# A change to a kernel

A Trainium2 kernel in raw Bass. Each change is traced through the code before it is run; then its result is given, and at the end why.

## The inputs

From the reference program:

~~~python
kernel_name = 'mk_gnn_resnorm_d1_gnn_r64_f66c49'
_drawn_inputs = setup_inputs
def setup_inputs(seed: int=0):
    np.random.seed(seed)
    _w = jnp.asarray
    def _rec_inputs():
        import jax
        import jax.numpy as jnp
        _gk = jax.random.key(seed)
        x = -0.000202 + 1 * jax.random.normal(jax.random.fold_in(_gk, 1), (100000, 128), jnp.float32)
        src = jax.random.randint(jax.random.fold_in(_gk, 2), (25000,), 0, 100000, jnp.int32)
        dst = jax.random.randint(jax.random.fold_in(_gk, 3), (25000,), 0, 100000, jnp.int32)
        _o = jnp.argsort(dst, stable=True)
        src = src[_o]
        dst = dst[_o]
        return (x, src, dst)
    x, src, dst = _rec_inputs()
    def _L0_gnn_setup():
        import jax, jax.numpy as jnp
        import numpy as np
        N_NODES = 50000
        N_EDGES = 12500
        H = 128
        T = 2
        key = jax.random.key(seed)
        ks = jax.random.split(key, 8)
        s = 0.05
        return {'h': jax.random.normal(ks[0], (N_NODES, H), jnp.float32), 'edges': jax.random.randint(ks[1], (N_EDGES, 2), 0, N_NODES, jnp.int64), 'W_msg': jax.random.normal(ks[2], (T, 2 * H, 2 * H), jnp.float32) * s, 'b_msg': jax.random.normal(ks[3], (T, 2 * H), jnp.float32) * s, 'W_ih': jax.random.normal(ks[4], (T, 3 * H, 2 * H), jnp.float32) * s, 'W_hh': jax.random.normal(ks[5], (T, 3 * H, H), jnp.float32) * s, 'b_ih': jax.random.normal(ks[6], (T, 3 * H), jnp.float32) * s, 'b_hh': jax.random.normal(ks[7], (T, 3 * H), jnp.float32) * s}
    _L0_gnn_all = _L0_gnn_setup()
    _L0_gnn_in = {k: v for k, v in _L0_gnn_all.items() if k in ('W_msg', 'b_msg', 'W_ih', 'W_hh', 'b_ih', 'b_hh')}
    del _L0_gnn_all
    return {'x': x, 'src': src, 'dst': dst, 'L0_gnn_W_msg': _L0_gnn_in['W_msg'], 'L0_gnn_b_msg': _L0_gnn_in['b_msg'], 'L0_gnn_W_ih': _L0_gnn_in['W_ih'], 'L0_gnn_W_hh': _L0_gnn_in['W_hh'], 'L0_gnn_b_ih': _L0_gnn_in['b_ih'], 'L0_gnn_b_hh': _L0_gnn_in['b_hh']}
def setup_inputs(seed=0):
    import zlib
    import numpy as np
    out = dict(_drawn_inputs(seed))
    spreads = {}
    factors = {'L0_gnn_b_msg': 6.613, 'L0_gnn_b_ih': 5.745, 'L0_gnn_b_hh': 8.0}
    for name, (base, spread) in spreads.items():
        noise = np.random.default_rng([zlib.crc32(name.encode()), seed]).standard_normal(out[name].shape)
        drawn = base * np.exp(spread * noise) if base else spread * noise
        out[name] = jnp.asarray(drawn.astype(out[name].dtype))
    for name, factor in factors.items():
        out[name] = (out[name] * factor).astype(out[name].dtype)
    return out
~~~

## The kernel

This version passes the check below. Parts that the changes do not touch are left out, as marked.

~~~python
from contextlib import ExitStack
import concourse.bass as bass
from concourse import mybir
P = 128
TILES = 4
SLOTS = P * TILES
# ... lines 7 to 13 stand in the diff
F32 = mybir.dt.float32
BF16 = mybir.dt.bfloat16
I32 = mybir.dt.int32
ALU = mybir.AluOpType
ACT = mybir.ActivationFunctionType
def build(nc, x, src, dst, W_msg, b_msg, W_ih, W_hh, b_ih, b_hh, out):
    N, H = x.shape
    E = src.shape[0]
    assert H == P and W_msg.shape[0] == 2
# ... lines 23 to 40 stand in the diff
        def sb(name, shape, dt=F32):
            return ctx.enter_context(nc.sbuf_tensor(name, shape, dt))
        def sem(name):
            return ctx.enter_context(nc.semaphore(name))
# ... lines 45 to 48 left out
        h_table = nc.dram_tensor("h_table", [N, P], F32, kind="Internal").ap()
        xd_spill = nc.dram_tensor("xd_spill", [NB, P, SLOTS], F32, kind="Internal").ap()
        rows_d = nc.dram_tensor("rows_d", [3, EP], BF16, kind="Internal").ap()
        deg_d = nc.dram_tensor("deg_d", [1, EP], F32, kind="Internal").ap()
# ... lines 53 to 58 stand in the diff
        hT = [sb(f"hT{k}", [P, SLOTS]) for k in range(2)]
        rz = [sb(f"rz{k}", [P, 2, 2 * P]) for k in range(2)]
# ... lines 61 to 67 left out
        stage = [sb(f"stage{k}", [P, 2 * TILES], I32) for k in range(RING)]
        stage_out = [sb(f"stage_out{k}", [P, TILES], I32) for k in range(WIDE)]
        WA = [sb(f"WA{t}", [P, 3 * P]) for t in range(2)]
        WD = [sb(f"WD{t}", [P, 3 * P]) for t in range(2)]
        WH = [sb(f"WH{t}", [P, 3 * P]) for t in range(2)]
        WB = [sb(f"WB{t}", [96, GATES], BF16) for t in range(2)]
        ident = sb("ident", [P, P])
        sel = sb("sel", [P, 3])
        eps_col = sb("eps_col", [P, 1])
        st = [sb(f"st{k}", [P, LN_ROWS, 6]) for k in range(2)]
        small = [sb(f"small{k}", [P, 8, LN_ROWS]) for k in range(2)]
        pad_idx = sb("pad_idx", [1, 2 * P], I32)
        psS = [ctx.enter_context(nc.psum_tensor(f"psS{k}", [P, SLOTS], F32)) for k in range(2)]
        psD = [ctx.enter_context(nc.psum_tensor(f"psD{k}", [P, SLOTS], F32)) for k in range(2)]
        psG = [ctx.enter_context(nc.psum_tensor(f"psG{k}", [P, 2, GATES], F32)) for k in range(2)]
# ... lines 83 to 86 left out
        def over_h1(cols, dt=F32):
# ... lines 88 to 129 left out
        staged = sem("staged")
# ... lines 131 to 133 left out
        carry_in = sem("carry_in")
        deg_ready = sem("deg_ready")
# ... lines 136 to 143 stand in the diff
                self.turned = sem(f"turned_{p}")
                self.scan_a = sem(f"scan_a_{p}")
# ... lines 146 to 150 left out
                self.npre_done = sem(f"npre_done_{p}")
                self.tanh_done = sem(f"tanh_done_{p}")
# ... lines 153 to 166 stand in the diff
        sct_staged = sem("sct_staged")
        scattered = sems("scattered", RING)
        staged2 = sem("staged2")
        xd_in = sems("xd_in", RING)
# ... lines 171 to 179 left out
        final_out = sems("final_out", WIDE)
        block = ctx.enter_context(nc.Block())
        def known(b):
# ... lines 183 to 204 stand in the diff
        def cols(b):
            return bass.ds(b * SLOTS, SLOTS)
# ... lines 207 to 210 left out
        def ln_p(s):
            return LN_TAIL_P if known(s) and s == LN_FULL else P
        @block.sync
        def _(sp):
# ... lines 215 to 250 left out
            def rows_load(R, b, u):
                k = u % RING
                if at_least(b, RING):
                    sp.wait_ge(R.gated, 2 * (b - RING) + 2)
                sp.dma_start(same[k][:, :], rows_d[0:1, cols(b)].broadcast_to([P, SLOTS]))\
                  .then_inc(R.rows_in[k], 16)
                for r in (1, 2):
                    sp.dma_start(degl[k][32 * (r - 1):32 * (r - 1) + 3, :],
# ... lines 259 to 271 stand in the diff
                sp.dma_start(lnbuf[k][0:ln_p(s)], ln_rows(x, s)).then_inc(ln_in[k], 16)
# ... lines 273 to 308 stand in the diff
                if at_least(b, RING):
                    sp.wait_ge(y_done, 2 * (b - RING) + 2)
                sp.dma_start(lnbuf[2][:, k * TILES:(k + 1) * TILES, :],
                             xd_spill[bass.ds(b, 1)].rearrange("a p (t f) -> (a p) t f", t=TILES))\
                  .then_inc(xd_in[k], 16)
# ... lines 314 to 321 stand in the diff
            nc.gpsimd.memset(pad_idx[:, P:2 * P], 0).then_inc(pad_set, 1)
# ... lines 323 to 326 left out
            nc.gpsimd.memset(eps_col[:, :], EPS).then_inc(consts, 1)
            def gather(buf, table, idx, k, done):
                for t in range(TILES):
                    nc.gpsimd.indirect_dma_start(
                        out=buf[:, t * P:(t + 1) * P], out_offset=None, in_=table,
                        in_offset=bass.IndirectOffsetOnAxis(ap=idx[:, k * TILES + t:k * TILES + t + 1], axis=0),
                    ).then_inc(done, 16)
            def scatter(table, buf, idx, t0, done):
                for t in range(TILES):
                    nc.gpsimd.indirect_dma_start(
                        out=table, out_offset=bass.IndirectOffsetOnAxis(ap=idx[:, t:t + 1], axis=0),
# ... lines 338 to 365 stand in the diff
                    wait_apart(pool, R2.turned, b - RING + 1)
                gather(srcbuf[u % RING], h_table, stage[u % RING], 0, R2.src_in[u % RING])
            def scatter_2(b, u):
                wait_apart(pool, out_staged, b + 1)
# ... lines 370 to 382 stand in the diff
                pool.wait_ge(final_out[u], (BODIES + (u == 0)) * 16 * TILES)
        @block.tensor
        def _(pe):
            pe.wait_ge(consts, 2)
            pe.wait_ge(idx_f, 1)
            for k, f in enumerate((f_idx[2], f_node, f_out)):
                for c in range(2):
                    last = nc.tensor.transpose(psG[k % 2][:, k // 2, c * P:(c + 1) * P], f[:, c * P:(c + 1) * P],
                                               ident[:, :])
            last.then_inc(idx_t, 1)
            pe.wait_ge(ends_ready, 1)
            pe.wait_ge(idx_ready, 1)
            for k, f in enumerate((f_local, f_head)):
                for c in range(2):
                    last = nc.tensor.matmul(psS[0][0:1, (2 * k + c) * P:(2 * k + c + 1) * P],
                                            f[:, c * P + P - 1:c * P + P], ident[:, :], start=True, stop=True)
            last.then_inc(ends_row, 1)
# ... lines 400 to 403 left out
            last.then_inc(carry_in, 1)
# ... lines 405 to 414 left out
            last.then_inc(w_t, 1)
            pe.wait_ge(w_tc, 1)
            pe.wait_ge(bm_ready, 1)
            for t in range(2):
# ... lines 419 to 424 left out
                for c in range(2):
                    last = nc.tensor.matmul(psG[t][0:96, 1, 0:3 * P], bm_rep[t][:, c, :], wihT[t][:, c, :],
                                            start=(c == 0), stop=(c == 1))
            last.then_inc(w_c, 1)
# ... lines 429 to 436 stand in the diff
                    nc.tensor.transpose(psS[v][:, t * P:(t + 1) * P], srcbuf[k][:, t * P:(t + 1) * P], ident[:, :])
                for t in range(TILES):
                    last = nc.tensor.transpose(psD[v][:, t * P:(t + 1) * P], dstbuf[k][:, t * P:(t + 1) * P],
                                               ident[:, :])
                last.then_inc(R.turned, 1)
            def gates(R, w, b, u, i):
# ... lines 443 to 449 stand in the diff
                        pe.wait_ge(R.npre_done, q - 1)
                    for t in range(2):
                        c = slice((2 * g + t) * P, (2 * g + t + 1) * P)
                        G = psG[g][:, t, :]
# ... lines 454 to 456 left out
                        last = nc.tensor.matmul(G[:, P:4 * P], hT[v][:, c], WH[w][:, :], start=False, stop=True)
                    last.then_inc(R.gated, 1)
# ... lines 459 to 469 stand in the diff
            for t in range(2):
                nc.scalar.activation(wihT[t][:, 0, :], psS[t][:, 0:3 * P], ACT.Copy)
                nc.scalar.activation(wihT[t][:, 1, :], psD[t][:, 0:3 * P], ACT.Copy)
                last = nc.scalar.activation(WH[t][:, :], psG[t][:, 0, 0:3 * P], ACT.Copy)
            last.then_inc(w_tc, 1)
            def evac(R, b, u):
                act.wait_ge(R.turned, b + 1)
                if at_least(b, 2):
                    act.wait_ge(R.gated, 2 * (b - 1))
                nc.scalar.activation(hT[u % 2][:, :], psD[u % 2][:, :], ACT.Copy).then_inc(R.hT_ready, 1)
            def sigmoids(R, b, g):
                q = 2 * b + g
                act.wait_ge(R.gated, q + 1)
                if at_least(b, 1):
                    act.wait_ge(R.updated, q - 1)
                nc.scalar.activation(rz[g][:, :, :], psG[g][:, :, P:3 * P], ACT.Sigmoid).then_inc(R.rz_ready, 1)
# ... lines 486 to 545 stand in the diff
                nc.scalar.activation(dstbuf[u % RING][:, :], h1[:, cols(b)], ACT.Copy)\
                  .then_inc(R2.dst_in[u % RING], 1)
            def f_sqrt(b, v):
                act.wait_ge(f_w, b + 1)
                nc.scalar.activation(small[v][:, 4, 0:TILES], small[v][:, 3, 0:TILES], ACT.Sqrt,
                                     bias=eps_col[:, :], scale=0.25).then_inc(f_sd, 1)
            def f_apply(b, u):
                act.wait_ge(f_coef, b + 1)
                y, v = y_rows(u), u % 2
                for t in range(TILES):
                    last = nc.scalar.activation(y[:, t, :], y[:, t, :], ACT.Identity,
# ... lines 557 to 563 stand in the diff
            def step_2(b, u, i):
                if at_least(b, 1):
# ... lines 566 to 572 left out
                if not known(b) or b + RING - 2 <= LAST and b >= 1:
                    load_h(b + RING - 2, u + RING - 2)
# ... lines 575 to 582 stand in the diff
            f_apply(LAST, 0)
        @block.vector
        def _(dve):
# ... lines 586 to 593 left out
            last = nc.vector.memset(ones_f, 1.0)
# ... lines 595 to 614 left out
            nc.vector.scalar_tensor_tensor(out=f_out, in0=f_same, scalar=SKIP, in1=f_node,
                                           op0=ALU.mult, op1=ALU.add).then_inc(idx_f, 1)
# ... lines 617 to 621 left out
            def stage_idx(b, u, ready, scat=False):
                d, a = (stage_out, slice(2, 3)) if scat else (stage, slice(0, 2))
                nc.vector.tensor_copy(d[u][:, :].rearrange("p (b k t) -> p b k t", b=1, t=TILES),
                                      idx_all[:, bass.ds(b, 1), a, :]).then_inc(ready, 1)
# ... lines 626 to 637 left out
            nc.vector.tensor_tensor_scan(carry[0:1, 1:2 * P + 1], ends[0:1, 2 * P:4 * P], ends[0:1, 0:2 * P], 0.0,
                                         ALU.mult, ALU.add).then_inc(carry_row, 1)
# ... lines 640 to 648 left out
            nc.vector.tensor_tensor(b_lo, f_deg, b_hi, ALU.subtract).then_inc(deg_ready, 1)
# ... lines 650 to 653 left out
            last.then_inc(bm_ready, 1)
# ... lines 655 to 657 left out
            for t in range(2):
# ... lines 659 to 677 left out
                last = nc.vector.scalar_tensor_tensor(out=WB[t][:, :], in0=part[t][2][0:96, :],
                                                      scalar=sel[0:96, 2:3], in1=pick[t][1][0:96, :],
                                                      op0=ALU.mult, op1=ALU.add)
# ... lines 681 to 687 stand in the diff
                if at_least(b, 1):
                    dve.wait_ge(R.scan_a, b)
                nc.vector.tensor_tensor_scan(aT[v][:, :], same[u % RING][:, :], psS[v][:, :],
                                             aT[1 - v][:, SLOTS - 1:SLOTS], ALU.mult, ALU.add).then_inc(R.scan_a, 1)
            def scan_dst(R, b, u):
                v = u % 2
                dve.wait_ge(R.hT_ready, b + 1)
                if R is R1:
                    if at_least(b, 1):
                        dve.wait_ge(R.scanned, b)
                    nc.vector.tensor_tensor_scan(dhT[v][:, :], same[u % RING][:, :], psD[v][:, :],
                                                 dhT[1 - v][:, SLOTS - 1:SLOTS], ALU.mult, ALU.add)\
                      .then_inc(R.scanned, 1)
                else:
                    nc.vector.tensor_tensor(dhT[v][:, :], deg_rep[u % RING], psD[v][:, :], ALU.mult)\
                      .then_inc(R.scanned, 1)
            def candidate(R, b, g):
                dve.wait_ge(R.rz_ready, 2 * b + g + 1)
                nc.vector.tensor_tensor(npre[g][:, :, :], rz[g][:, :, 0:P], psG[g][:, :, 3 * P:4 * P],
                                        ALU.mult).then_inc(R.rh_done, 1)
# ... lines 708 to 724 stand in the diff
                return h1[:, bass.ds(b * SLOTS + g * 2 * P, 2 * P)].rearrange("p (t f) -> p t f", t=2)
            def moments(v, n, rows, bn, total, w):
                S, T = small[v], st[v]
                dve.wait_ge(bn[0], bn[1])
                nc.vector.tensor_tensor(S[0:n, 0, 0:rows], T[0:n, 0:rows, 1], T[0:n, 0:rows, 4], ALU.add)
                nc.vector.tensor_tensor(S[0:n, 1, 0:rows], T[0:n, 0:rows, 1], T[0:n, 0:rows, 4], ALU.subtract)
                nc.vector.tensor_tensor(S[0:n, 2, 0:rows], T[0:n, 0:rows, 2], T[0:n, 0:rows, 5], ALU.add)\
                  .then_inc(total[0], 1)
                dve.wait_ge(total[0], 2 * total[1] - 1)
                nc.vector.tensor_tensor(S[0:n, 1, 0:rows], S[0:n, 1, 0:rows], S[0:n, 1, 0:rows], ALU.mult)\
                  .then_inc(total[0], 1)
# ... lines 736 to 816 stand in the diff
            for k in range(2):
# ... lines 818 to 829 stand in the diff
                nc.vector.tensor_tensor(y[:, 2 * g:2 * g + 2, :], hout[g][:, :, :],
                                        lnbuf[2][:, TILES * k + 2 * g:TILES * k + 2 * g + 2, :], ALU.add)\
                  .then_inc(y_done, 1)
            def y_stats(b, u, g):
                dve.wait_ge(y_done, 2 * b + g + 1)
                for t in (2 * g, 2 * g + 1):
                    last = nc.vector.bn_stats(st[u % 2][:, t, :], y_rows(u)[:, t, :])
                if g == 1:
                    last.then_inc(f_bn, 1)
# ... lines 839 to 841 left out
            def finish(b, v):
                S = small[v]
                dve.wait_ge(f_sd, b + 1)
                nc.vector.reciprocal(S[:, 5, 0:TILES], S[:, 4, 0:TILES]).then_inc(f_rs, 1)
                dve.wait_ge(f_rs, b + 1)
                nc.vector.scalar_tensor_tensor(out=S[:, 7, 0:TILES], in0=S[:, 0, 0:TILES], scalar=-0.5,
                                               in1=S[:, 5, 0:TILES], op0=ALU.mult, op1=ALU.mult).then_inc(f_coef, 1)
# ... lines 849 to 855 stand in the diff
                stage_idx(b, u, out_staged, scat=True)
                if more:
# ... lines 858 to 869 left out
                if at_least(b, 1):
                    finish(b - 1, (u - 1) % 2)
# ... lines 872 to 879 stand in the diff
            finish(LAST, 0)
# ... lines 881 to 896 left out
~~~

## The check

Each version is built for the chip and then run in the instruction-level simulator with its race detector on. The run must end, and the outputs must be finite and agree with the reference within bounds. A version can fail by a data race, a semaphore race, a deadlock, NaN or inf, wrong values, a read of memory that it has not written, or a refusal by the build. The simulator fills memory that was never written with NaN and refuses most reads of bytes that still belong to an earlier tile.

## Change 1, to the kernel above

~~~diff
--- before.py
+++ after.py
@@ -7,7 +7,7 @@
 RING = 4
 WIDE = 8
 LAG = 4
-APPLY_LAG = 7
+SCT_LAG = 2
 LN_ROWS = 16
 SKIP = float(1 << 20)
 EPS = 1e-5
@@ -23,18 +23,26 @@
     NB = -(-E // SLOTS)
     NT = NB * TILES
     EP = NB * SLOTS
-    BODIES = (NB - 1) // WIDE
-    assert NB == BODIES * WIDE + 1 and BODIES >= 4
     LAST = NB - 1
+    BODIES1 = LAST // RING
+    BODIES = LAST // WIDE
+    assert NB == BODIES1 * RING + 1 == BODIES * WIDE + 1
+    HALF = BODIES1 // 2
+    FIRST_B = HALF * RING
+    assert HALF >= 2 and BODIES1 - HALF >= 3 and SCT_LAG <= RING
     LN_FULL = N // (P * LN_ROWS)
     LN_TAIL_P = (N - LN_FULL * P * LN_ROWS) // LN_ROWS
     assert LN_TAIL_P * LN_ROWS + LN_FULL * P * LN_ROWS == N and 0 < LN_TAIL_P < P
-    LN_1A = 4 * BODIES
-    LN_BODIES = (LN_FULL - LN_1A) // 4
-    assert LN_1A + 4 * LN_BODIES == LN_FULL and LN_BODIES == BODIES
-    COPY = -(-N // (NB * 16)) * 16
-    COPY_LAST = N - COPY * LAST
-    assert 0 < COPY_LAST <= COPY
+    assert LN_FULL == 2 * (LAST - FIRST_B) == LAST
+    CHUNKS = 2 * FIRST_B
+    COPY = N // (CHUNKS * 16) * 16
+    COPY_REST = N - COPY * CHUNKS
+    assert 0 < COPY_REST < COPY and COPY_REST % 16 == 0
+    LN_STEPS = 14
+    assert LN_STEPS < LN_ROWS
+    GUESS = float(0x5f3759df - (1 << 30) - (1 << 22))
+    STAGED_IN_LOOP = 2 * (LAST - 2 - FIRST_B) + 1
+    assert STAGED_IN_LOOP == LAST - 3
     GATES = 4 * P
     ctx = ExitStack()
     with ctx:
@@ -53,6 +61,7 @@
         h1 = sb("h1", [P, EP])
         srcbuf = [sb(f"srcbuf{k}", [P, SLOTS]) for k in range(RING)]
         dstbuf = [sb(f"dstbuf{k}", [P, SLOTS]) for k in range(RING)]
+        sctbuf = [sb(f"sctbuf{k}", [P, SLOTS]) for k in range(RING)]
         lnbuf = [sb(f"lnbuf{k}", [P, LN_ROWS, P]) for k in range(4)]
         aT = [sb(f"aT{k}", [P, SLOTS]) for k in range(2)]
         dhT = [sb(f"dhT{k}", [P, SLOTS]) for k in range(2)]
@@ -136,8 +145,10 @@
         deg_out = sem("deg_out")
         spilled = sems("spilled", RING)
         copied = sems("copied", 2)
+        rest_copied = sem("rest_copied")
         class Round:
-            def __init__(self, p):
+            def __init__(self, p, wide):
+                self.wide = wide
                 self.src_in = sems(f"src_in_{p}_", RING)
                 self.dst_in = sems(f"dst_in_{p}_", RING)
                 self.rows_in = sems(f"rows_in_{p}_", RING)
@@ -153,14 +164,11 @@
                 self.diff_done = sem(f"diff_done_{p}")
                 self.zd_done = sem(f"zd_done_{p}")
                 self.updated = sem(f"updated_{p}")
-        R1, R2 = Round("1"), Round("2")
+        R1, R2 = Round("1", RING), Round("2", WIDE)
         ln_in = sems("ln_in", 4)
         ln_out = sems("ln_out", 4)
         ln_bn = sem("ln_bn")
-        ln_sum = sem("ln_sum")
-        ln_w = sem("ln_w")
-        ln_sd = sem("ln_sd")
-        ln_rs = sem("ln_rs")
+        ln_chain = sem("ln_chain")
         ln_coef = sem("ln_coef")
         ln_done = sem("ln_done")
         h1_staged = sem("h1_staged")
@@ -183,22 +191,27 @@
             return isinstance(b, int)
         def at_least(b, n):
             return not known(b) or b >= n
-        def bodies(eng, step):
-            for u in range(WIDE):
-                step(u, u, 0)
-            with eng.Fori(1, BODIES - 1) as i:
-                for u in range(WIDE):
-                    step(i * WIDE + u, u, i)
-            for u in range(WIDE):
-                step((BODIES - 1) * WIDE + u, u, BODIES - 1)
-        def ln_bodies(eng, step):
-            for k in range(4):
-                step(LN_1A + k, k, BODIES)
-            with eng.Fori(1, LN_BODIES) as j:
-                for k in range(4):
-                    step(j * 4 + LN_1A + k, k, j + BODIES)
-        def uses(u, i):
-            return i * (WIDE // RING) + u // RING
+        def body(step, wide, i):
+            for u in range(wide):
+                step(i * wide + u, u, i)
+        def bodies(eng, step, wide, first, n, peel_last=True):
+            body(step, wide, first)
+            with eng.Fori(first + 1, first + n - (1 if peel_last else 0)) as i:
+                body(step, wide, i)
+            if peel_last:
+                body(step, wide, first + n - 1)
+        def round_1(eng, step_a, step_b):
+            bodies(eng, step_a, RING, 0, HALF, False)
+            bodies(eng, step_b, RING, HALF, BODIES1 - HALF)
+            step_b(LAST, 0, BODIES1)
+        def round_2(eng, step):
+            bodies(eng, step, WIDE, 0, BODIES)
+            step(LAST, 0, BODIES)
+        def uses(R, u, i):
+            return i * (R.wide // RING) + u // RING
+        def stream(b, u, i, g):
+            q = (b - FIRST_B) * 2 + g
+            return q, (2 * u + g) % 4, (i - HALF) * 2 + u // 2
         def wait_apart(eng, semaphore, value):
             eng.wait_ge(semaphore, value)
             eng.sem_inc(sp_steps if eng.engine == mybir.EngineType.SP else pool_steps, 1)
@@ -259,13 +272,13 @@
                                  rows_d[r:r + 1, cols(b)].broadcast_to([3, SLOTS])).then_inc(R.rows_in[k], 16)
                 if R is R2:
                     sp.dma_start(deg_rep[k], deg_d[:, cols(b)].broadcast_to([P, SLOTS])).then_inc(R.rows_in[k], 16)
-            def copy_chunk(b, u):
-                if at_least(b, 2):
-                    wait_apart(sp, copied[u % 2], (b - (u % 2)) * 8)
-                n = COPY_LAST if known(b) and b == LAST else COPY
-                sp.dma_start(h_table[bass.ds(b * COPY, n), :].rearrange("(a r) f -> a (r f)", a=16),
-                             x[bass.ds(b * COPY, n), :].rearrange("(a r) f -> a (r f)", a=16))\
-                  .then_inc(copied[u % 2], 16)
+            def copy_chunks(b):
+                for g in range(2):
+                    if at_least(b, 1):
+                        wait_apart(sp, copied[g], b * 16)
+                    sp.dma_start(h_table[bass.ds((b * 2 + g) * COPY, COPY), :].rearrange("(a r) f -> a (r f)", a=16),
+                                 x[bass.ds((b * 2 + g) * COPY, COPY), :].rearrange("(a r) f -> a (r f)", a=16))\
+                      .then_inc(copied[g], 16)
             def ln_load(s, k, before):
                 if not known(before) or before > 0:
                     wait_apart(sp, ln_out[k], before * 16)
@@ -273,36 +286,36 @@
             def ln_store(s, k):
                 sp.wait_ge(ln_done, s + 1)
                 sp.dma_start(ln_rows(out, s), lnbuf[k][0:ln_p(s)]).then_inc(ln_out[k], 16)
-            def step(b, u, i):
+            def spill(b, u, i):
+                sp.wait_ge(R1.dst_in[u % RING], (uses(R1, u, i) + 1) * 16 * TILES)
+                sp.dma_start(xd_spill[bass.ds(b, 1)].rearrange("a p f -> (a p) f"),
+                             dstbuf[u % RING][:, :]).then_inc(spilled[u % RING], 16)
+            def step_a(b, u, i):
+                rows_load(R1, b + 2, u + 2)
+                spill(b, u, i)
+                copy_chunks(b)
+            def step_b(b, u, i):
                 if not known(b) or b + 2 <= LAST:
                     rows_load(R1, b + 2, u + 2)
-                copy_chunk(b, u)
-                if u % 2 == 1 and (not known(b) or b // 2 + 1 < LN_1A):
-                    ln_load(4 * i + u // 2 + 1, (u // 2 + 1) % 4, i + (u == WIDE - 1))
-                if u % 2 == 0 and at_least(b, 6):
-                    ln_store(4 * i + u // 2 - 3, (u // 2 + 1) % 4)
-                sp.wait_ge(R1.dst_in[u % RING], (uses(u, i) + 1) * 16 * TILES)
-                sp.dma_start(xd_spill[bass.ds(b, 1)].rearrange("a p f -> (a p) f"),
-                             dstbuf[u % RING][:, :]).then_inc(spilled[u % RING], 16)
+                spill(b, u, i)
+                for g in range(2):
+                    q, k, before = stream(b, u, i, g)
+                    if at_least(b, FIRST_B + 1):
+                        ln_store(q - 2, (k + 2) % 4)
+                    if not known(q) or q + 2 <= LN_FULL:
+                        ln_load(q + 2, (k + 2) % 4, before + (k >= 2))
             rows_load(R1, 0, 0)
             rows_load(R1, 1, 1)
+            sp.dma_start(h_table[CHUNKS * COPY:N, :].rearrange("(a r) f -> a (r f)", a=16),
+                         x[CHUNKS * COPY:N, :].rearrange("(a r) f -> a (r f)", a=16)).then_inc(rest_copied, 16)
             ln_load(0, 0, 0)
-            bodies(sp, step)
-            step(LAST, 0, BODIES)
-            for g in range(LN_1A - 2, LN_1A):
-                ln_store(g, g % 4)
-            def step_b(s, k, before):
-                ln_load(s, k, before)
-                if at_least(s, LN_1A + 2):
-                    ln_store(s - 2, (k + 2) % 4)
-            ln_bodies(sp, step_b)
-            step_b(LN_FULL, 0, BODIES + LN_BODIES)
-            ln_store(LN_FULL - 1, 3)
+            ln_load(1, 1, 0)
+            round_1(sp, step_a, step_b)
             ln_store(LN_FULL, 0)
             for u in range(RING):
-                sp.wait_ge(spilled[u], (uses(0, BODIES) + (u == 0)) * 16)
+                sp.wait_ge(spilled[u], (BODIES1 + (u == 0)) * 16)
             for k in range(4):
-                sp.wait_ge(ln_out[k], (BODIES + LN_BODIES + (k == 0)) * 16)
+                sp.wait_ge(ln_out[k], (LN_FULL // 4 + (k == 0)) * 16)
             sp.wait_ge(R1.updated, 2 * NB)
             def xd_load(b, u):
                 k = u % RING
@@ -314,8 +327,7 @@
             def step_2(b, u, i):
                 rows_load(R2, b, u)
                 xd_load(b, u)
-            bodies(sp, step_2)
-            step_2(LAST, 0, BODIES)
+            round_2(sp, step_2)
         @block.gpsimd
         def _(pool):
             nc.gpsimd.memset(pad_idx[:, 0:P], -1).then_inc(pad_set, 1)
@@ -338,28 +350,41 @@
                         in_=buf[:, (t0 + t) * P:(t0 + t + 1) * P], in_offset=None,
                         bounds_check=N - 1, oob_is_err=False,
                     ).then_inc(done, 16)
-            def step(b, u, i):
-                k = u % RING
+            def gather_src(b, u):
                 wait_apart(pool, staged, b + 1)
                 if at_least(b, RING):
                     wait_apart(pool, R1.turned, b - RING + 1)
-                gather(srcbuf[k], x, stage[k], 0, R1.src_in[k])
+                gather(srcbuf[u % RING], x, stage[u % RING], 0, R1.src_in[u % RING])
+            def gather_dst(b, u, i):
+                k = u % RING
                 if at_least(b, RING):
                     wait_apart(pool, R1.updated, 2 * (b - RING) + 2)
-                    wait_apart(pool, spilled[k], uses(u, i) * 16)
+                    wait_apart(pool, spilled[k], uses(R1, u, i) * 16)
                 gather(dstbuf[k], x, stage[k], 1, R1.dst_in[k])
-            bodies(pool, step)
-            step(LAST, 0, BODIES)
-            pool.wait_ge(copied[0], (LAST // 2 + 1) * 16)
-            pool.wait_ge(copied[1], (LAST // 2) * 16)
+            def scatter_1(q, k):
+                wait_apart(pool, sct_staged, q + 1)
+                wait_apart(pool, h1_staged, q + 1)
+                scatter(h_table, sctbuf[k], stage_out[k], 0, scattered[k])
+            def step_a(b, u, i):
+                gather_src(b, u)
+                gather_dst(b, u, i)
             def step_b(b, u, i):
-                wait_apart(pool, sct_staged, b + 1)
-                wait_apart(pool, h1_staged, b + 1)
-                scatter(h_table, srcbuf[u % RING], stage_out[u % RING], 0, scattered[u % RING])
-            bodies(pool, step_b)
-            step_b(LAST, 0, BODIES)
-            for u in range(RING):
-                pool.wait_ge(scattered[u], (uses(0, BODIES) + (u == 0)) * 16 * TILES)
+                if known(b) and b == FIRST_B + SCT_LAG:
+                    for g in range(2):
+                        pool.wait_ge(copied[g], FIRST_B * 16)
+                    pool.wait_ge(rest_copied, 16)
+                gather_src(b, u)
+                q, k, _ = stream(b, u, i, 0)
+                if at_least(b, FIRST_B + SCT_LAG):
+                    scatter_1(q - 2 * SCT_LAG, (k - 2 * SCT_LAG) % 4)
+                gather_dst(b, u, i)
+                if at_least(b, FIRST_B + SCT_LAG):
+                    scatter_1(q + 1 - 2 * SCT_LAG, (k + 1 - 2 * SCT_LAG) % 4)
+            round_1(pool, step_a, step_b)
+            for j in range(2 * (LAST - FIRST_B - SCT_LAG) + 2, NB):
+                scatter_1(j, j % 4)
+            for k in range(4):
+                pool.wait_ge(scattered[k], (LAST // 4 + (k == 0)) * 16 * TILES)
             def gather_2(b, u):
                 wait_apart(pool, staged2, b + 1)
                 if at_least(b, RING):
@@ -370,13 +395,12 @@
                 wait_apart(pool, f_done, b + 1)
                 scatter(out, y_rows(u).rearrange("p r f -> p (r f)"), stage_out[u], 0, final_out[u])
             for k in range(4):
-                pool.wait_ge(ln_out[k], (BODIES + LN_BODIES + (k == 0)) * 16)
+                pool.wait_ge(ln_out[k], (LN_FULL // 4 + (k == 0)) * 16)
             def step_2(b, u, i):
                 gather_2(b, u)
                 if at_least(b, LAG):
                     scatter_2(b - LAG, (u - LAG) % WIDE)
-            bodies(pool, step_2)
-            step_2(LAST, 0, BODIES)
+            round_2(pool, step_2)
             for b in range(LAST - LAG + 1, LAST + 1):
                 scatter_2(b, b % WIDE)
             for u in range(WIDE):
@@ -429,8 +453,8 @@
             pe.wait_ge(w_ready, 1)
             def turn(R, b, u, i, dst_n):
                 k, v = u % RING, u % 2
-                pe.wait_ge(R.src_in[k], (uses(u, i) + 1) * 16 * TILES)
-                pe.wait_ge(R.dst_in[k], (uses(u, i) + 1) * dst_n)
+                pe.wait_ge(R.src_in[k], (uses(R, u, i) + 1) * 16 * TILES)
+                pe.wait_ge(R.dst_in[k], (uses(R, u, i) + 1) * dst_n)
                 if at_least(b, 2):
                     pe.wait_ge(R.scanned, b - 1)
                 for t in range(TILES):
@@ -443,7 +467,7 @@
                 v = u % 2
                 pe.wait_ge(R.scanned, b + 1)
                 pe.wait_ge(R.hT_ready, b + 1)
-                pe.wait_ge(R.rows_in[u % RING], (uses(u, i) + 1) * (48 if R is R1 else 64))
+                pe.wait_ge(R.rows_in[u % RING], (uses(R, u, i) + 1) * (48 if R is R1 else 64))
                 for g in range(2):
                     q = 2 * b + g
                     if at_least(b, 1):
@@ -459,11 +483,11 @@
             for R, w, dst_n in ((R1, 0, 16 * TILES), (R2, 1, 1)):
                 def step(b, u, i):
                     if not known(b) or b < LAST:
-                        turn(R, b + 1, (u + 1) % WIDE, i + (u == WIDE - 1), dst_n)
+                        turn(R, b + 1, (u + 1) % R.wide, i + (u == R.wide - 1), dst_n)
                     gates(R, w, b, u, i)
                 turn(R, 0, 0, 0, dst_n)
-                bodies(pe, step)
-                step(LAST, 0, BODIES)
+                bodies(pe, step, R.wide, 0, LAST // R.wide)
+                step(LAST, 0, LAST // R.wide)
         @block.scalar
         def _(act):
             act.wait_ge(w_t, 1)
@@ -486,60 +510,45 @@
             def tanhs(R, b, g):
                 act.wait_ge(R.npre_done, 2 * b + g + 1)
                 nc.scalar.activation(nn[g][:, :, :], npre[g][:, :, :], ACT.Tanh).then_inc(R.tanh_done, 1)
-            def ln_sqrt(s, v):
-                act.wait_ge(ln_w, s + 1)
-                nc.scalar.activation(small[v][0:ln_p(s), 4, :], small[v][0:ln_p(s), 3, :], ACT.Sqrt,
-                                     bias=eps_col[0:ln_p(s), :]).then_inc(ln_sd, 1)
-            def ln_apply(s, k, piece=None):
+            def ln_apply(s, k, rows):
                 act.wait_ge(ln_coef, s + 1)
                 n, v = ln_p(s), k % 2
-                rows = range(LN_ROWS) if piece is None else range(4 * piece, 4 * piece + 4)
                 for r in rows:
                     last = nc.scalar.activation(lnbuf[k][0:n, r, :], lnbuf[k][0:n, r, :], ACT.Identity,
                                                 bias=small[v][0:n, 7, r:r + 1], scale=small[v][0:n, 6, r:r + 1])
-                if piece in (None, 3):
+                if rows[-1] == LN_ROWS - 1:
                     last.then_inc(ln_done, 1)
-            def step(b, u, i):
+            def stage_h1(q, k, before):
+                act.wait_ge(R1.updated, 2 * q + 2)
+                if at_least(q, 4):
+                    act.wait_ge(scattered[k], before * 16 * TILES)
+                nc.scalar.activation(sctbuf[k][:, :], h1[:, cols(q)], ACT.Copy).then_inc(h1_staged, 1)
+            def step_a(b, u, i):
+                if at_least(b, 1):
+                    tanhs(R1, b - 1, 1)
+                evac(R1, b + 1, u + 1)
+                sigmoids(R1, b, 0)
+                tanhs(R1, b, 0)
+                sigmoids(R1, b, 1)
+            def step_b(b, u, i):
                 for g in range(2):
-                    w = 2 * u + g
+                    q, k, before = stream(b, u, i, g)
                     if g == 1:
                         tanhs(R1, b, 0)
-                    elif at_least(b, 1):
+                    else:
                         tanhs(R1, b - 1, 1)
-                    if g == 0 and (not known(b) or b < LAST):
-                        evac(R1, b + 1, u + 1)
-                    if at_least(b, 2) and w % 4 == 0:
-                        ln_sqrt(4 * i + w // 4 - 1, (w // 4 - 1) % 2)
-                    if at_least(b, 3) and not (known(b) and 2 * b + g < APPLY_LAG):
-                        a = w - APPLY_LAG
-                        ln_apply(4 * i + a // 4, (a // 4) % 4, a % 4)
+                        if not known(b) or b < LAST:
+                            evac(R1, b + 1, u + 1)
+                    if not known(q) or q <= STAGED_IN_LOOP:
+                        stage_h1(q, k, before)
                     sigmoids(R1, b, g)
+                    if at_least(q, 1):
+                        ln_apply(q - 1, (k - 1) % 4, range(LN_ROWS))
             evac(R1, 0, 0)
-            bodies(act, step)
-            step(LAST, 0, BODIES)
+            round_1(act, step_a, step_b)
             tanhs(R1, LAST, 1)
-            for a in range(2 * NB - APPLY_LAG, 4 * LN_1A):
-                ln_apply(a // 4, (a // 4) % 4, a % 4)
-            def stage_h1(b, u, i):
-                k = u % RING
-                act.wait_ge(R1.updated, 2 * b + 2)
-                if at_least(b, RING):
-                    act.wait_ge(scattered[k], uses(u, i) * 16 * TILES)
-                else:
-                    act.wait_ge(R1.turned, NB)
-                nc.scalar.activation(srcbuf[k][:, :], h1[:, cols(b)], ACT.Copy).then_inc(h1_staged, 1)
-            def step_b(s, k, before):
-                j = before - BODIES
-                for u in (2 * k, 2 * k + 1):
-                    stage_h1(j * WIDE + u, u, j)
-                ln_sqrt(s, k % 2)
-                if at_least(s, LN_1A + 1):
-                    ln_apply(s - 1, (k - 1) % 4)
-            ln_bodies(act, step_b)
-            stage_h1(LAST, 0, BODIES)
-            ln_sqrt(LN_FULL, 0)
-            ln_apply(LN_FULL - 1, 3)
-            ln_apply(LN_FULL, 0)
+            for j in range(STAGED_IN_LOOP + 1, NB):
+                stage_h1(j, j % 4, j // 4)
             def load_h(b, u):
                 if at_least(b, RING):
                     act.wait_ge(R2.updated, 2 * (b - RING) + 2)
@@ -557,7 +566,7 @@
                                                 bias=small[v][:, 7, t:t + 1], scale=small[v][:, 5, t:t + 1])
                 last.then_inc(f_done, 1)
             for u in range(RING):
-                act.wait_ge(spilled[u], (uses(0, BODIES) + (u == 0)) * 16)
+                act.wait_ge(spilled[u], (BODIES1 + (u == 0)) * 16)
             for u in range(RING - 1):
                 load_h(u, u)
             evac(R2, 0, 0)
@@ -575,8 +584,7 @@
                 if at_least(b, 1):
                     f_sqrt(b - 1, (u - 1) % 2)
                 sigmoids(R2, b, 1)
-            bodies(act, step_2)
-            step_2(LAST, 0, BODIES)
+            round_2(act, step_2)
             tanhs(R2, LAST, 1)
             f_apply(LAST - 1, (LAST - 1) % WIDE)
             f_sqrt(LAST, 0)
@@ -681,7 +689,7 @@
             last.then_inc(w_ready, 1)
             def scan_src(R, b, u, i):
                 v = u % 2
-                dve.wait_ge(R.rows_in[u % RING], (uses(u, i) + 1) * (48 if R is R1 else 64))
+                dve.wait_ge(R.rows_in[u % RING], (uses(R, u, i) + 1) * (48 if R is R1 else 64))
                 dve.wait_ge(R.turned, b + 1)
                 if at_least(b, 2):
                     dve.wait_ge(R.gated, 2 * (b - 1))
@@ -708,17 +716,15 @@
                 dve.wait_ge(R.rh_done, 2 * b + g + 1)
                 nc.vector.tensor_tensor(npre[g][:, :, :], npre[g][:, :, :], psG[g][:, :, 0:P],
                                         ALU.add).then_inc(R.npre_done, 1)
-            def update(R, b, u, g, to, between=(None, None)):
+            def update(R, b, u, g, to, between=None):
                 h = dstbuf[u % RING][:, g * 2 * P:(g + 1) * 2 * P].rearrange("p (t f) -> p t f", t=2)
                 dve.wait_ge(R.tanh_done, 2 * b + g + 1)
                 nc.vector.tensor_tensor(dd[g][:, :, :], h, nn[g][:, :, :], ALU.subtract).then_inc(R.diff_done, 1)
-                if between[0]:
-                    between[0]()
+                if between:
+                    between()
                 dve.wait_ge(R.diff_done, 2 * b + g + 1)
                 nc.vector.tensor_tensor(dd[g][:, :, :], rz[g][:, :, P:2 * P], dd[g][:, :, :], ALU.mult)\
                   .then_inc(R.zd_done, 1)
-                if between[1]:
-                    between[1]()
                 dve.wait_ge(R.zd_done, 2 * b + g + 1)
                 nc.vector.tensor_tensor(to, nn[g][:, :, :], dd[g][:, :, :], ALU.add).then_inc(R.updated, 1)
             def h1_group(b, g):
@@ -736,81 +742,97 @@
                 dve.wait_ge(total[0], 2 * total[1])
                 nc.vector.scalar_tensor_tensor(out=S[0:n, 3, 0:rows], in0=S[0:n, 2, 0:rows], scalar=4.0 / P,
                                                in1=S[0:n, 1, 0:rows], op0=ALU.mult, op1=ALU.add).then_inc(w, 1)
-            def ln_stats(s, k, rows):
-                n, v = ln_p(s), k % 2
+            def ln_chain_step(s, k, c):
+                n, S, T = ln_p(s), small[k % 2], st[k % 2]
+                row = [S[0:n, j, :] for j in range(8)]
+                if c == 0:
+                    dve.wait_ge(ln_bn, s + 1)
+                    if at_least(s, 2):
+                        dve.wait_ge(ln_done, s - 1)
+                    nc.vector.tensor_tensor(row[0], T[0:n, :, 1], T[0:n, :, 4], ALU.add)
+                    nc.vector.tensor_tensor(row[1], T[0:n, :, 1], T[0:n, :, 4], ALU.subtract)
+                    last = nc.vector.tensor_tensor(row[2], T[0:n, :, 2], T[0:n, :, 5], ALU.add)
+                else:
+                    dve.wait_ge(ln_chain, s * (LN_STEPS - 1) + c)
+                    if c == 1:
+                        nc.vector.scalar_tensor_tensor(out=row[1], in0=row[1], scalar=-0.5, in1=row[1],
+                                                       op0=ALU.mult, op1=ALU.mult)
+                        last = nc.vector.tensor_scalar(row[2], row[2], -2.0 / P, -EPS / 2, ALU.mult, ALU.add)
+                    elif c == 2:
+                        last = nc.vector.tensor_tensor(row[3], row[1], row[2], ALU.add)
+                    elif c == 3:
+                        last = nc.vector.tensor_scalar(row[4].bitcast(I32), row[3].bitcast(I32), -0.5, GUESS,
+                                                       ALU.mult, ALU.add)
+                    elif c == LN_STEPS - 1:
+                        nc.vector.tensor_scalar(row[6], row[4], 2.0, None, ALU.mult)
+                        last = nc.vector.scalar_tensor_tensor(out=row[7], in0=row[0], scalar=-1.0, in1=row[4],
+                                                              op0=ALU.mult, op1=ALU.mult)
+                    elif (c - 4) % 3 == 0:
+                        last = nc.vector.tensor_tensor(row[1], row[4], row[4], ALU.mult)
+                    elif (c - 4) % 3 == 1:
+                        last = nc.vector.tensor_tensor(row[1], row[1], row[3], ALU.mult)
+                    else:
+                        last = nc.vector.scalar_tensor_tensor(out=row[4], in0=row[1], scalar=1.5, in1=row[4],
+                                                              op0=ALU.add, op1=ALU.mult)
+                last.then_inc(ln_coef if c == LN_STEPS - 1 else ln_chain, 1)
+            def ln_stats(s, k, before, rows):
+                n = ln_p(s)
+                if rows[0] == 0:
+                    dve.wait_ge(ln_in[k], before * 16 + 16)
                 for r in rows:
-                    last = nc.vector.bn_stats(st[v][0:n, r, :], lnbuf[k][0:n, r, :])
-                if rows[-1] == LN_ROWS - 1:
-                    last.then_inc(ln_bn, 1)
-            def ln_begin(s, k, before):
-                dve.wait_ge(ln_in[k], before * 16 + 16)
-            def ln_moments(s, k):
-                if at_least(s, 2):
-                    dve.wait_ge(ln_done, s - 1)
-                moments(k % 2, ln_p(s), LN_ROWS, (ln_bn, s + 1), (ln_sum, s + 1), ln_w)
-            def ln_finish(s, v):
-                n, S = ln_p(s), small[v]
-                dve.wait_ge(ln_sd, s + 1)
-                nc.vector.reciprocal(S[0:n, 5, :], S[0:n, 4, :]).then_inc(ln_rs, 1)
-                dve.wait_ge(ln_rs, s + 1)
-                nc.vector.tensor_scalar(S[0:n, 6, :], S[0:n, 5, :], 2.0, None, ALU.mult)
-                nc.vector.scalar_tensor_tensor(out=S[0:n, 7, :], in0=S[0:n, 0, :], scalar=-1.0, in1=S[0:n, 5, :],
-                                               op0=ALU.mult, op1=ALU.mult).then_inc(ln_coef, 1)
-            def step(b, u, i):
+                    last = nc.vector.bn_stats(st[k % 2][0:n, r, :], lnbuf[k][0:n, r, :])
+                    if r == LN_ROWS - 1:
+                        last.then_inc(ln_bn, 1)
+                    if at_least(s, 1) and r < LN_STEPS:
+                        ln_chain_step(s - 1, (k - 1) % 4, r)
+            def next_indices(b, u, i):
+                dve.wait_ge(R1.src_in[u % RING], (uses(R1, u, i) + 1) * 16 * TILES)
+                dve.wait_ge(R1.dst_in[u % RING], (uses(R1, u, i) + 1) * 16 * TILES)
+                stage_idx(b + RING, u % RING, staged)
+            def sct_indices(q, k, before):
+                if at_least(q, 4):
+                    dve.wait_ge(scattered[k], before * 16 * TILES)
+                stage_idx(q, k, sct_staged, scat=True)
+            def step_a(b, u, i):
+                next_indices(b, u, i)
+                scan_src(R1, b + 1, (u + 1) % RING, i + (u == RING - 1))
+                if at_least(b, 1):
+                    update(R1, b - 1, u - 1, 1, h1_group(b - 1, 1))
+                candidate(R1, b, 0)
+                scan_dst(R1, b + 1, u + 1)
+                update(R1, b, u, 0, h1_group(b, 0))
+                candidate(R1, b, 1)
+            def step_b(b, u, i):
+                more = not known(b) or b < LAST
                 if not known(b) or b + RING <= LAST:
-                    dve.wait_ge(R1.src_in[u % RING], (uses(u, i) + 1) * 16 * TILES)
-                    dve.wait_ge(R1.dst_in[u % RING], (uses(u, i) + 1) * 16 * TILES)
-                    stage_idx(b + RING, u % RING, staged)
+                    next_indices(b, u, i)
                 for g in range(2):
-                    w = 2 * u + g
-                    more = not known(b) or b < LAST
-                    if g == 0 and more:
-                        scan_src(R1, b + 1, u + 1 if u + 1 < WIDE else 0, i + (u + 1 == WIDE))
-                    if g == 1 and more:
+                    q, k, before = stream(b, u, i, g)
+                    if not known(q) or q <= STAGED_IN_LOOP:
+                        sct_indices(q, k, before)
+                    streams = not known(q) or q <= LN_FULL
+                    if streams:
+                        ln_stats(q, k, before, range(LN_STEPS))
+                    else:
+                        for c in range(LN_STEPS):
+                            ln_chain_step(LN_FULL, 0, c)
+                    if more and g == 0:
+                        scan_src(R1, b + 1, (u + 1) % RING, i + (u == RING - 1))
+                    if more and g == 1:
                         scan_dst(R1, b + 1, u + 1)
-                    s, k, r = 4 * i + w // 4, (w // 4) % 4, 4 * (w % 4)
-                    if more and w % 4 == 0:
-                        ln_begin(s, k, i)
-                    fill = (lambda: ln_stats(s, k, range(r, r + 2)), lambda: ln_stats(s, k, range(r + 2, r + 4)))
-                    fill = fill if more else (None, None)
-                    if g == 1:
-                        update(R1, b, u, 0, h1_group(b, 0), fill)
-                    elif at_least(b, 1):
-                        update(R1, b - 1, u - 1, 1, h1_group(b - 1, 1), fill)
+                    tail = (lambda: ln_stats(q, k, before, range(LN_STEPS, LN_ROWS))) if streams else None
+                    if g == 0:
+                        update(R1, b - 1, u - 1, 1, h1_group(b - 1, 1), tail)
                     else:
-                        fill[0]()
-                        fill[1]()
-                    if more and w % 4 == 3:
-                        ln_moments(s, k)
-                    if w % 4 == 1 and at_least(b, 2):
-                        ln_finish(4 * i + w // 4 - 1, (w // 4 - 1) % 2)
+                        update(R1, b, u, 0, h1_group(b, 0), tail)
                     candidate(R1, b, g)
             dve.wait_ge(w_ready, 1)
             scan_src(R1, 0, 0, 0)
             scan_dst(R1, 0, 0)
-            bodies(dve, step)
-            step(LAST, 0, BODIES)
+            round_1(dve, step_a, step_b)
             update(R1, LAST, 0, 1, h1_group(LAST, 1))
-            def stage_sct(b, u, i):
-                if at_least(b, RING):
-                    dve.wait_ge(scattered[u % RING], uses(u, i) * 16 * TILES)
-                stage_idx(b, u % RING, sct_staged, scat=True)
-            def step_b(s, k, before):
-                j = before - BODIES
-                for u in (2 * k, 2 * k + 1):
-                    stage_sct(j * WIDE + u, u, j)
-                ln_begin(s, k, before)
-                ln_stats(s, k, range(LN_ROWS))
-                ln_moments(s, k)
-                if at_least(s, LN_1A + 1):
-                    ln_finish(s - 1, (k - 1) % 2)
-            ln_bodies(dve, step_b)
-            stage_sct(LAST, 0, BODIES)
-            ln_begin(LN_FULL, 0, BODIES + LN_BODIES)
-            ln_stats(LN_FULL, 0, range(LN_ROWS))
-            ln_moments(LN_FULL, 0)
-            ln_finish(LN_FULL - 1, 1)
-            ln_finish(LN_FULL, 0)
+            for j in range(STAGED_IN_LOOP + 1, NB):
+                sct_indices(j, j % 4, j // 4)
             for u in range(RING):
                 stage_idx(u, u, staged2)
             dve.wait_ge(R1.scanned, NB)
@@ -818,12 +840,12 @@
                 last = nc.vector.memset(aT[k][:, SLOTS - 1:SLOTS], 0.0)
             link(last)
             for u in range(RING):
-                dve.wait_ge(scattered[u], (uses(0, BODIES) + (u == 0)) * 16 * TILES)
+                dve.wait_ge(scattered[u], (LAST // 4 + (u == 0)) * 16 * TILES)
             dve.wait_ge(ln_done, LN_FULL + 1)
             def residual(b, u, i, g):
                 y, k = y_rows(u), u % RING
                 if g == 0:
-                    dve.wait_ge(xd_in[k], uses(u, i) * 16 + 16)
+                    dve.wait_ge(xd_in[k], uses(R2, u, i) * 16 + 16)
                     if not known(i) or i > 0:
                         dve.wait_ge(final_out[u], i * 16 * TILES)
                 dve.wait_ge(R2.updated, 2 * b + g + 1)
@@ -849,7 +871,7 @@
             def step_2(b, u, i):
                 more = not known(b) or b < LAST
                 if not known(b) or b + RING <= LAST:
-                    dve.wait_ge(R2.src_in[u % RING], (uses(u, i) + 1) * 16 * TILES)
+                    dve.wait_ge(R2.src_in[u % RING], (uses(R2, u, i) + 1) * 16 * TILES)
                     stage_idx(b + RING, u % RING, staged2)
                 if not known(i) or i > 0:
                     dve.wait_ge(final_out[u], i * 16 * TILES)
@@ -872,8 +894,7 @@
                 candidate(R2, b, 1)
             scan_src(R2, 0, 0, 0)
             scan_dst(R2, 0, 0)
-            bodies(dve, step_2)
-            step_2(LAST, 0, BODIES)
+            round_2(dve, step_2)
             update(R2, LAST, 0, 1, hout[1][:, :, :])
             residual(LAST, 0, BODIES, 1)
             y_stats(LAST, 0, 1)
~~~

### Trace

1. Hunks in order.
 - Constants: `SCT_LAG` and LN_STEPS in; HALF, FIRST_B, CHUNKS and COPY derived.
 - Buffers: four `sctbuf` [128,512] F32.
 - Semaphores: `rest_copied` and `ln_chain` in; `ln_sum`, `ln_w`, `ln_sd`, `ln_rs` out. `Round` gets `wide`.
 - Loop helpers: round 1 is unrolled by 4 and split into `step_a`/`step_b`; `uses` takes R; `stream` is new.
 - SP: two copies per block in the first half, LN loads and stores in the second, `spill` split out.
 - Pool: scatters interleaved with round-1 gathers.
 - PE: `uses` and `R.wide`.
 - ACT: LN sqrt removed, `stage_h1` into `sctbuf`, apply per tile.
 - DVE: reciprocal square root by bit guess and Newton steps, scatter indices inside round 1, `update` with one filler.

2. Constants. E=25000 gives NB=49, LAST=48, BODIES1=12, BODIES=6, HALF=6, FIRST_B=24. LN_FULL=48 and the tail has 106 partitions. `2 * (LAST - FIRST_B)` = 48. CHUNKS=48, COPY = 100000//768*16 = 2080, rest 160 = 10*16. STAGED_IN_LOOP = 2*22+1 = 45 = LAST-3. All asserts hold, and 99840+160 rows cover N.

3. Space: does 8192 B more fit? h1 100352; src, dst, sct 24576; lnbuf 32768; aT, dhT, hT 12288; rz 4096; WA/WD/WH 9216; WB 2048; ident 512; st 768; small 1024; pad_idx 1024; stage and stage_out 256; sel and eps about 64. That is 188992 B. Lines 61 to 67 are left out; `npre`, `nn`, `dd`, `hout` at two [128,2,128] F32 each add 8192, `same` 4096, `degl` about 4096, `idx_all` about 2352, giving about 207728. The Trainium skill's SBUF page leaves about 208 KiB = 212992 usable. It is tight, and those shapes are inferred, so some risk of a refusal remains; the printed lines show no overflow.

4. Loop indices. `step_a` runs i=0, then Fori 1..5: b=0..23. `step_b` runs i=6, Fori 7..10, i=11, then b=48. For b=24+4m+u, `stream` gives q=8m+2u+g, k=(2u+g)%4=q%4 and before=2m+u//2=q//4. At b=47, g=1: q=47, k=3, before=11. At b=48: q=48, k=0, before=12. `uses(R1,...)` is i, and i+1 at the wrap `i + (u == RING - 1)`. RING is even, so the u%2 parities of aT, hT and psS survive.

5. Copies. SP waits `copied[g] >= b*16` before its next copy on that semaphore; the last value is 24*16=384. Pool waits `FIRST_B * 16` = 384 on both and `rest_copied` 16 at b=26, in the peeled body i=6 where b is known. Can a scatter overtake a copy? The first `scatter_1` follows those waits, and all copies are issued by SP at b≤23. Ordered by completion counts.

6. Scatter ring. At b=26 pool issues scatter 0, `gather_dst(26)`, scatter 1; at b=48 scatters 44 and 45; afterwards range(46,49). Each waits `sct_staged` and `h1_staged` at q+1. Staging q≥4 waits `scattered[k]` at before*64, so q=44 waits 11*64, scatters 0,4..40. Both `sctbuf[k]` and `stage_out[k]` are therefore free when rewritten, and no later increment can fill that count early, because the next scatter on k needs this staging. Final waits: 12*64, and 13*64 for k=0; right.

7. Does pool's interleaving deadlock? DVE at block b waits scatter q-4, which pool issues at its block b after `gather_src(b)` (`staged` b+1 from DVE block b-4, `turned` b-3). That scatter was staged at DVE and ACT block b-2. DVE block b-2 needs gathers only up to b-1, issued earlier. ACT block b's `evac(b+1)` needs `gather_dst(b+1)`; pool reaches it after scatters staged no later than block b-1. `gather_dst(b)` needs `updated` for b-4 and the spill of b-4. SP's `ln_store(q-2)` needs ACT's apply in iteration q-1, behind none of SP's later loads. No cycle appears.

8. `stage_h1(q)` reads h1 block q after `updated` 2q+2. The closest case is q=45, at ACT b=46, g=1: value 92 is made by DVE at b=46, g=0 through `update(R1, b - 1, ...)`, whose tanh ACT issued earlier. Closed. Blocks 46..48 are staged after `tanhs(R1, LAST, 1)`, which lets the last update finish.

9. LN streaming. `ln_load(q + 2, (k + 2) % 4, before + (k >= 2))`: q=2 loads tile 4 into slot 0 with 1, waiting `ln_out[0]` 16 after `ln_store(0)`. q=46 loads the 106-partition tail, with q a Python int so `ln_p` gives 106. q=48, 49 store 46, 47; then 48. `ln_apply(q-1)` covers 0..48, the last at q=49. Is `ln_load(1)`, now issued at the start, over setup data in lnbuf[1]? The printed setup view is `over_h1`; the remaining lines are left out.

10. Chain order. Step c waits `ln_chain` at 13s+c; steps 0..12 each add one, so dependent reads sit behind a semaphore as the VectorE page demands. Step 0 waits `ln_bn` s+1, given by row 15 of the tail in the preceding `update`. It also waits `ln_done` s-1, which frees rows 6 and 7 of `small[k%2]` from apply s-2. For s=48, q=49 runs all 14 steps with k=0. `st` is rewritten only two tiles later, after step 1's `ln_chain` wait has covered step 0's reads of it.

11. Chain arithmetic. row[3] = -0.5d² - 2M2/P - EPS/2 = -a/2, with a = 4var+EPS, the quantity the old sqrt took. Its int bits are -2^31 + bits(a) - 2^23; times -0.5 gives 2^30 + 2^22 - bits(a)/2; GUESS removes 2^30+2^22, leaving 0x5f3759df - bits(a)/2. Does fp32 conversion of int32 spoil it? Rounding is up to some 64 units of the bit pattern, a relative error near 1e-5 in a guess that is already a few percent off. It is positive and below 2^31. Steps 4..12 are three passes of y(1.5 - a y²/2), enough for fp32. row[6]=2y and row[7]=-S0*y match the removed `ln_finish`. Operands are SBUF, 4-byte and aligned, with fp32 immediates. The `bitcast` name is not otherwise printed; a small build risk.

12. Removed waits. `srcbuf` no longer stages h1, so the old wait on `R1.turned` NB goes. Round 2's first gathers into srcbuf wait `staged2`, which DVE raises after `scan_src` of block 48 waited `turned` 49; ordered. `load_h` into dstbuf follows `spilled` 12/13*16 and `stage_h1(48)`, which waits `updated` 98. Round 2's lnbuf writes follow `ln_out` through SP and `xd_in`. The DVE waits on `scattered` before reusing `stage_out`.

13. DVE order in `update`: the filler moves between diff and product only; dd[g] and nn[g] keep their semaphores. For LAST `more` is false and no scan is issued. PE's `(u + 1) % R.wide` gives the right slot and count, for instance u=3, i=5: block 24, slot 0, wait 7*64.

14. Weighing. No certain fault was met. The riskiest new access is the rewrite of `sctbuf[k]` while scatters are in flight, closed by `act.wait_ge(scattered[k], before * 16 * TILES)`. Residual risks are the narrow SBUF margin and the int32 `tensor_scalar`. The forecast is that it passes.

Verdict before the run: it passes the check (chance of passing: 79 in 100).

### Result

The version passed the check.

## Why change 1 passed

A near version deadlocked:

~~~text
DeadlockException: Deadlock detected!
simulate(): machine quiescent with 29 timeline(s) still parked — deadlock:
  core 0 I-2334: parked on SemWait { wait: SyncWait { sync_type: semaphore, id: 191, ant_name: Some("sct_staged"), wait_mode: sem_ge_imm, wait_value: Some(47), wait_reg: None }, receive_overhead_ns: 8 }
  core 0 I-3739: parked on SemWait { wait: SyncWait { sync_type: semaphore, id: 154, ant_name: Some("src_in_2_0"), wait_mode: sem_ge_imm, wait_value: Some(64), wait_reg: None }, receive_overhead_ns: 12 }
[cut]
~~~

From that version to this one:

~~~diff
--- before.py
+++ after.py
@@ -754,5 +754,5 @@
                     last = nc.vector.tensor_tensor(row[2], T[0:n, :, 2], T[0:n, :, 5], ALU.add)
                 else:
-                    dve.wait_ge(ln_chain, s * LN_STEPS + c)
+                    dve.wait_ge(ln_chain, s * (LN_STEPS - 1) + c)
                     if c == 1:
                         nc.vector.scalar_tensor_tensor(out=row[1], in0=row[1], scalar=-0.5, in1=row[1],
@@ -776,6 +776,4 @@
                                                               op0=ALU.add, op1=ALU.mult)
                 last.then_inc(ln_coef if c == LN_STEPS - 1 else ln_chain, 1)
-                if c == LN_STEPS - 1:
-                    dve.sem_inc(ln_chain, 1)
             def ln_stats(s, k, before, rows):
                 n = ln_p(s)
@@ -816,4 +814,7 @@
                     if streams:
                         ln_stats(q, k, before, range(LN_STEPS))
+                    else:
+                        for c in range(LN_STEPS):
+                            ln_chain_step(LN_FULL, 0, c)
                     if more and g == 0:
                         scan_src(R1, b + 1, (u + 1) % RING, i + (u == RING - 1))
~~~

The easiest place to break was the end of the LayerNorm pipeline. `ln_stats(q, ...)` runs the chain of tile q-1, so tile 48's chain needs a trip at q=49, where no tile 49 exists and `streams` is false. This version runs it under `else:` with `ln_chain_step(LN_FULL, 0, c)`, whose last step raises `ln_coef` to 49. ACT's `ln_apply(48)` waits for that value.

The near version has no such branch, so `ln_coef` stops at 48. Likely (ACT's own wait is in the cut part) ACT parks in `ln_apply(48)` and never reaches `tanhs(R1, LAST, 1)`. DVE then parks in `update(R1, LAST, 0, 1, ...)` on `tanh_done` 98, before `sct_indices(46, ...)`. `sct_staged` stays at 46, which is the printed wait for 47. Pool never reaches round 2's gathers, which is the printed `src_in_2_0` wait for 64.

The near version's other difference is inert: 13 attached increments plus `dve.sem_inc(ln_chain, 1)` make 14 per tile, matching `s * LN_STEPS + c`. The rule comes from the code: every waited count needs its increments.

On a chip. No chip run of this version is shown, and a pass in the simulator leaves that open.

The trace in hindsight. The forecast was right. Step 10 decided it: "For s=48, q=49 runs all 14 steps with k=0" names exactly the trip that the near version lacks, though without tracing what its absence would starve. Step 9's count, `ln_apply(q-1)` over tiles 0 to 48, is the waiting side.

The recount agrees on 207728 B, 384 for the copies, 11*64 for q=44, 92 for q=45, 13s+c for the chain and 7*64 for block 24.

Step 3 rested on left-out shapes and step 9 left `lnbuf[1]` at setup open. The pass settles the space, the `bitcast` and int32 operand at build, and, for the simulator, the early `ln_load(1, 1, 0)` and the values of the bit guess.

To carry over. When a stage is moved one tile behind in a software pipeline, check that the last tile's lagging stage is still issued after the stream ends, and count its semaphore up to the consumer's final wait.
